# A change to a kernel

A Trainium2 kernel in Tile for eight cores. Each change is traced through the code before it is run; then its result is given, and at the end why.

## The inputs

From the reference program:

~~~python
kernel_name = 'mk_prb_d2_jaxref_r4_c83c49'
~~~

The reference program's inputs, by name, type and shape, before any split over the cores:

~~~text
L0_attn_x: bfloat16 [4, 2048, 256]
L0_attn_Wa: bfloat16 [256, 256]
L0_attn_Wx: bfloat16 [256, 256]
L0_attn_ba: bfloat16 [256]
L0_attn_bx: bfloat16 [256]
L0_attn_Lam: bfloat16 [256]
L0_ffn_Wq: bfloat16 [256, 1024]
L0_ffn_bq: bfloat16 [1024]
L0_ffn_Wk: bfloat16 [256, 1024]
L0_ffn_bk: bfloat16 [1024]
L0_ffn_Wv: bfloat16 [256, 1024]
L0_ffn_bv: bfloat16 [1024]
L0_ffn_Wr: bfloat16 [256, 16]
L0_ffn_br: bfloat16 [16]
L0_ffn_Wo: bfloat16 [256, 256]
L0_ffn_bo: bfloat16 [256]
L1_attn_W_q: bfloat16 [256, 256]
L1_attn_b_q: bfloat16 [256]
L1_attn_W_k: bfloat16 [256, 256]
L1_attn_b_k: bfloat16 [256]
L1_attn_W_v: bfloat16 [256, 256]
L1_attn_b_v: bfloat16 [256]
L1_attn_W_o: bfloat16 [256, 256]
L1_attn_b_o: bfloat16 [256]
L1_ffn_W_r: bfloat16 [256, 256]
L1_ffn_W_k: bfloat16 [256, 256]
L1_ffn_W_v: bfloat16 [256, 256]
L1_ffn_mu_r: bfloat16 [256]
L1_ffn_mu_k: bfloat16 [256]
~~~

## The kernel

This version passes the check below. Parts that the changes do not touch are left out, as marked.

~~~python
import math
from contextlib import ExitStack
import numpy as np
from concourse import bass, mybir
from concourse.masks import make_identity
F32 = mybir.dt.float32
BF = mybir.dt.bfloat16
I32 = mybir.dt.int32
U32 = mybir.dt.uint32
AF = mybir.ActivationFunctionType
OP = mybir.AluOpType
ds = bass.ds
LN8 = math.log(8.0)
def input_shard_spec():
    return {
        "L0_attn_x": (("core_a", "core_b"), None, None),
        "L0_attn_Wa": (None, "hbm"),
        "L0_attn_Wx": (None, "hbm"),
        "L0_attn_ba": ("hbm",),
        "L0_attn_bx": ("hbm",),
        "L0_attn_Lam": ("hbm",),
    }
SUM_MAX = 1e25
N_SUMS = 32 + 128
def kernel(tc, ins, outs):
    nc = tc.nc
    pid = nc.partition_id()
    masks = mask_tensors(nc)
    ins = {k: v[tuple(slice(None) for _ in v.shape)] for k, v in ins.items()}
    unsafe = emit(tc, ins, outs[0], pid, masks, False)
    with tc.If(unsafe > 0):
        emit(tc, ins, outs[0], pid, masks, True)
# ... lines 33 to 51 left out
def emit(tc, ins, out, pid, masks, safe):
    nc = tc.nc
    V, S, G, PE = nc.vector, nc.scalar, nc.gpsimd, nc.tensor
    mask_d, me_d, far_d = masks
    par = pid % 2
    b2 = (pid // 2) * 2
    partner = b2 + (1 - par)
    with ExitStack() as es:
        cp = es.enter_context(tc.sbuf_pool(name="const", bufs=1))
# ... lines 61 to 67 left out
        def psS():
            return s_pool[0].tile([128, 2, 512], F32, name="S", tag="S", bufs=3)
        def psS1():
            return s_pool[0].tile([128, 3, 512], F32, name="S1", tag="S1", bufs=2)
        def tileP():
            if s_pool[1]:
                return s_pool[2].tile([128, 3, 512], BF, name="P1", tag="P1", bufs=2 if safe else 6)
            return s_pool[2].tile([128, 2, 512], BF, name="P", tag="P", bufs=5 if safe else 9)
        def switch_spool():
            s_es.close()
            s_pool[1] = 1
            s_pool[0] = s_es.enter_context(tc.psum_pool(name="psS1", bufs=2, reuse_waits="tile"))
            s_pool[2] = s_es.enter_context(tc.sbuf_pool(name="pP1", bufs=1, reuse_waits="tile"))
        def psA():
            return pp.tile([128, 512], F32, name="acc", tag="acc", bufs=1)
        def psM(shape=(128, 512), dt=F32):
            return pp.tile(list(shape), dt, name="m", tag="m", bufs=1)
        ET = mybir.EngineType
# ... lines 86 to 88 left out
        PB = 7
        x_all = ap_.tile([128, 2, 8, 256], BF, name="x_all")
# ... lines 91 to 94 left out
        identf = cp.tile([128, 128], F32, name="identf")
        make_identity(nc, identf[:])
        ident = cp.tile([128, 128], BF, name="ident")
        V.tensor_copy(ident[:], identf[:])
        ones = cp.tile([128, 128], BF, name="ones")
        G.memset(ones[:], 1.0)
        onesf = cp.tile([128, 128], F32, name="onesf")
        G.memset(onesf[:], 1.0)
        quarter = cp.tile([128, 1], F32, name="quarter")
        G.memset(quarter[:], 0.25)
        wz = wp.tile([128, 512], BF, name="wz", tag="ts0", bufs=3)
# ... lines 106 to 109 left out
        eps = cp.tile([128, 1], F32, name="eps")
        G.memset(eps[:], 1e-5)
        rsum = cp.tile([128, N_SUMS], F32, name="rsum")
        dum = cp.tile([128, 1], F32, name="dum")
        S.activation(dum[:], eps[:], AF.Sqrt)
        hl8 = cp.tile([128, 1], F32, name="hl8")
        G.memset(hl8[:], -0.5 * LN8)
        def load(eng, name, shape, src, dt=BF):
            t = cp.tile(shape, dt, name="c_" + name)
            eng.dma_start(out=t[:], in_=src)
            return t
# ... lines 121 to 125 left out
        rgc = cp.tile([128, 3], BF, name="rgc")
# ... lines 127 to 130 left out
        Wqkv = ap_.tile([128, 3, 2, 1024], BF, name="Wqkv", tag="ev")
# ... lines 132 to 137 left out
        b3 = ap_.tile([1, 3, 1024], BF, name="b3", tag="t6")
# ... lines 139 to 143 left out
        W1k = load(nc.sync, "W1k", [128, 2, 256], k2(ins["L1_attn_W_k"][:, :]))
# ... lines 145 to 149 left out
        c1b = cp.tile([128, 5, 2], BF, name="c1b")
# ... lines 151 to 157 left out
        def newton_rstd(var, n):
            v = wp.tile([128, n], F32, name="nr_v", tag="nr_v%d" % n)
            G.tensor_scalar(v[:], var, 1e-5, None, OP.add)
            ti = wp.tile([128, n], I32, name="nr_t", tag="nr_t%d" % n)
            V.tensor_scalar(ti[:], v[:].bitcast(I32), 1, None, OP.logical_shift_right)
            y = wp.tile([128, n], F32, name="nr_y", tag="nr_y%d" % n)
            V.tensor_scalar(y[:].bitcast(I32), ti[:], -1.0, 1597463007.0, OP.mult, OP.add)
            G.tensor_scalar(v[:], v[:], -0.5, None, OP.mult)
            a = wp.tile([128, n], F32, name="nr_a", tag="nr_a%d" % n)
# ... lines 167 to 172 left out
        ab = cp.tile([128, 3], F32, name="ab")
        am = cp.tile([128, 1], F32, name="am")
        wrf = cp.tile([128, 2, 16], F32, name="wrf")
        G.tensor_copy(wrf[:], Wr[:])
        G.tensor_scalar(ab[:], rgc[:], 0.5, None, OP.mult)
        xnT = ap_.tile([128, 2, 2, 1024], BF, name="xnT", tag="t_xnT")
        xn = ap_.tile([128, 2, 8, 256], BF, name="xn", tag="t_xn")
        mv = cp.tile([128, 2, 8, 2], F32, name="mv")
        ssq = cp.tile([128, 5, 2], F32, name="ssq")
        junk = wp.tile([128, 256], BF, name="junk", tag="ts2", bufs=3)
# ... lines 183 to 186 left out
        for n in range(8):
            for t in range(2):
                if (t, n) not in on_act:
                    st = wp.tile([128, 6], F32, name="bn", tag="bn", bufs=4)
# ... lines 191 to 193 left out
        m2 = cp.tile([128, 5], F32, name="m2")
# ... lines 195 to 199 left out
        sd = cp.tile([128, 16], F32, name="sd")
        S.activation(sd[:].rearrange("p (t n) -> p t n", t=2), mv[:, :, :, 1], AF.Sqrt, bias=eps[:])
        rs = cp.tile([128, 16], F32, name="rs")
        V.reciprocal(rs[:], sd[:])
        nmr = cp.tile([128, 16], F32, name="nmr")
# ... lines 205 to 208 left out
        for t in range(2):
            for n0 in (0, 4):
                for n in range(n0, n0 + 4):
                    j = t * 8 + n
                    if n in (1, 4, 6):
# ... lines 214 to 219 left out
        for t in range(2):
            for n0 in (0, 4):
                tp = s_pool[0].tile([128, 2, 4, 128], BF, name="tpS", tag="S", bufs=3)
                for n in range(4):
                    for k in range(2):
                        PE.transpose(tp[:, k, n, :], xn[:, t, n0 + n, k * 128:(k + 1) * 128], ident[:])
                        PE.matmul(xm_ps[:, k:k + 1], lhsT=xn[:, t, n0 + n, k * 128:(k + 1) * 128],
                                  rhs=ones[:, 0:1], start=(cnt == 0 and k == 0), stop=(cnt == 15),
                                  skip_group_check=True)
                    cnt += 1
                dst = xnT[:, :, t, n0 * 128:(n0 + 4) * 128].rearrange("p k (n c) -> p k n c", n=4)
                if n0 == 0:
                    S.copy(dst, tp[:])
                else:
                    V.tensor_copy(dst, tp[:])
        tha = ap_.tile([128, 2, 1024], F32, name="tha", tag="b8a")
        thu = ap_.tile([128, 2, 2, 1024], BF, name="thu", tag="b8d")
        sqbt = ap_.tile([128, 2, 2048], BF, name="sqbt", tag="b8e")
        thx, u = thu[:, 0], thu[:, 1]
        sq, bt = sqbt[:, 0, :], sqbt[:, 1, :]
        atat = ap_.tile([128, 2, 2048], F32, name="atat", tag="b16")
        at, at2 = atat[:, 0, :], atat[:, 1, :]
        def gate(W, o, bi, t):
            ps = psS()
            for h in range(2):
                for k in range(2):
                    PE.matmul(ps[:, h, :], lhsT=W[:, k, :], rhs=xnT[:, k, t, h * 512:(h + 1) * 512],
                              start=(k == 0), stop=(k == 1))
            S.activation(o[:, t, :], ps[:].rearrange("p a b -> p (a b)"), AF.Tanh, bias=ab[:, bi:bi + 1], scale=0.5)
        G.tensor_scalar(am[:], am[:], 0.5, 0.5, OP.mult, OP.add)
        G.tensor_scalar(am[:], am[:], 1.0, None, OP.min)
        xm = cp.tile([128, 2], F32, name="xm")
# ... lines 252 to 255 left out
        rt = cp.tile([1, 64], F32, name="rt")
# ... lines 257 to 260 left out
        idx = cp.tile([1, 8], U32, name="idx")
        V.max_index(idx[:], l8, lg)
        V.tensor_scalar(rt[:, 24:25], l8[:, 0:1], -1.0, None, OP.mult)
        e16 = cp.tile([1, 16], F32, name="e16")
# ... lines 265 to 267 left out
        Wqs = cp.tile([128, 2, 4, 64], BF, name="Wqs")
        Wks = cp.tile([128, 2, 4, 64], BF, name="Wks")
        Wvs = cp.tile([128, 2, 4, 64], BF, name="Wvs")
        bsr = cp.tile([1, 3, 4, 64], BF, name="bsr")
        for j in range(2):
            V.tensor_copy(Wqs[:, :, j, :], Wq[:, :, ds(hs[j] * 64, 64)])
            V.tensor_copy(Wks[:, :, j, :], Wk[:, :, ds(hs[j] * 64, 64)])
        for j in range(4):
            G.tensor_copy(bsr[:, :, j, :], b3[:, :, ds(hs[j] * 64, 64)])
        V.reciprocal(rt[:, 26:27], rt[:, 25:26])
        V.tensor_scalar(rt[:, 27:28], rt[:, 26:27], -1.0, None, OP.mult)
# ... lines 279 to 288 left out
        for j in range(2, 4):
            V.tensor_copy(Wqs[:, :, j, :], Wq[:, :, ds(hs[j] * 64, 64)])
            V.tensor_copy(Wks[:, :, j, :], Wk[:, :, ds(hs[j] * 64, 64)])
        g_ps = psM()
        for i in range(3):
            for pr in range(2):
                PE.matmul(g_ps[:, 6 + i * 2 + pr:7 + i * 2 + pr],
                          lhsT=bsr[0:1, i, 2 * pr:2 * pr + 2, :].rearrange("p a b -> p (a b)"),
                          rhs=ones[0:1, 0:1], start=True, stop=True, skip_group_check=True)
        PE.matmul(g_ps[:, 0:4], lhsT=onesf[0:1, 0:128], rhs=g, start=True, stop=True, skip_group_check=True)
        PE.matmul(g_ps[0:64, 4:6], lhsT=onesf[0:1, 0:64], rhs=rt[:, 40:44:2], start=True, stop=True,
                  skip_group_check=True, tile_position=(0, 0))
        PE.matmul(g_ps[64:128, 4:6], lhsT=onesf[0:1, 0:64], rhs=rt[:, 41:44:2], start=True, stop=True,
                  skip_group_check=True, tile_position=(0, 64))
        gb = cp.tile([128, 12], F32, name="gb")
        V.tensor_copy(gb[:], g_ps[:, 0:12])
        gall = gb[:, 0:6]
        bsel = gb[:, 6:12].rearrange("p (a b) -> p a b", a=3)
        g2 = cp.tile([128, 2], F32, name="g2")
        V.scalar_tensor_tensor(g2[:], gall[:, 4:6], 0.125, gall[:, 4:6], OP.mult, OP.mult)
        for j in range(4):
            V.tensor_scalar(Wvs[:, :, j, :], Wv[:, :, ds(hs[j] * 64, 64)], gall[:, j:j + 1], None, OP.mult)
        QT = ap_.tile([128, 2, 1024], BF, name="QT")
        KT = ap_.tile([128, 2, 2048], BF, name="KT")
        V0 = ap_.tile([128, 16, 256], BF, name="V0")
        def projQ(pr, hlist=(0, 1)):
            for h in hlist:
                ps = psM()
                for k in range(2):
                    PE.matmul(ps[:], lhsT=Wqs[:, k, 2 * pr:2 * pr + 2, :].rearrange("p a b -> p (a b)"),
                              rhs=xnT[:, k, ds(par, 1), h * 512:(h + 1) * 512], start=(k == 0), stop=(k == 1))
                V.tensor_scalar(QT[:, pr, h * 512:(h + 1) * 512], ps[:], bsel[:, 0, pr:pr + 1], g2[:, pr:pr + 1],
                                OP.add, OP.mult)
        def projK(pr, q, ps=None):
            ps = psM() if ps is None else ps
            for k in range(2):
                PE.matmul(ps[:], lhsT=Wks[:, k, 2 * pr:2 * pr + 2, :].rearrange("p a b -> p (a b)"),
                          rhs=xnT[:, k, q // 2, (q % 2) * 512:(q % 2 + 1) * 512], start=(k == 0), stop=(k == 1))
            V.tensor_scalar(KT[:, pr, q * 512:(q + 1) * 512], ps[:], bsel[:, 1, pr:pr + 1], None, OP.add)
        def projV(kt0):
            ps = psM((128, 2, 256))
            for q in range(2):
                kt = kt0 + q
                for k in range(2):
                    PE.matmul(ps[:, q, :], lhsT=xnT[:, k, kt // 8, (kt % 8) * 128:(kt % 8 + 1) * 128],
                              rhs=Wvs[:, k, :, :].rearrange("p a b -> p (a b)"), start=(k == 0), stop=(k == 1))
            V.tensor_copy(V0[:, kt0:kt0 + 2, :], ps[:])
        at_tv = at.rearrange("p (i two) -> p two i", two=2)
        u_tv = u.rearrange("p t i -> p (t i)").rearrange("p (i two) -> p two i", two=2)
        def wide(kind, a, t):
            ps = psS()
            if kind == "V":
                pv = ps[:].rearrange("p a (b c) -> p (a b) c", b=2)
                for q in range(4):
                    kt = a + q
                    for k in range(2):
                        PE.matmul(pv[:, q, :], lhsT=xnT[:, k, kt // 8, (kt % 8) * 128:(kt % 8 + 1) * 128],
                                  rhs=Wvs[:, k, :, :].rearrange("p a b -> p (a b)"), start=(k == 0), stop=(k == 1))
                V.tensor_copy(V0[:, a:a + 4, :], pv)
# ... lines 348 to 352 left out
            V.tensor_scalar(KT[:, a, t * 1024:(t + 1) * 1024], ps[:].rearrange("p a b -> p (a b)"),
                            bsel[:, 1, a:a + 1], None, OP.add)
        projQ(0, (0,))
        wide("K", 0, 0)
# ... lines 357 to 361 left out
        for t in range(2):
            G.tensor_scalar(thx[:, t, :], thx[:, t, :], 1.0, None, OP.add)
            G.tensor_tensor(u_tv[:, t, :], thx[:, t, :], xnT[:, ds(par, 1), t, :].rearrange("p o i -> p (o i)"),
                            OP.mult)
        yt = ap_.tile([128, 2048], BF, name="yt", tag="t6")
        yown = ap_.tile([128, 1024], BF, name="yown")
        yrec = ap_.tile([128, 1024], BF, name="yrec")
        ytv = yt[:].rearrange("p (i two) -> p two i", two=2)
        RG = [list(range(8))]
        def bcast(ev, mine, rep):
            with tc.collective(replica_groups=RG, shared_outs=[ev], sems=1) as cc:
                (recv,) = cc.sems
                cc.remote_dma_broadcast_einops(ev, mine, remote_sem=recv, repeat=rep)
                cc.wait_inc(recv, 16, acquire=[ev])
        def rg_sqrt():
            S.activation(sq, at2, AF.Sqrt, bias=quarter[:], scale=-0.25)
            for _ in range(4):
                if lo:
                    pop("lo", lo)
        def rg_bt(t):
            sl = slice(t * 1024, (t + 1) * 1024)
            V.tensor_tensor(bt[:, sl], sq[:, sl], u.rearrange("p t i -> p (t i)")[:, sl], OP.mult)
        def rg_scan(q):
            sl = slice(q * 512, (q + 1) * 512)
            V.tensor_tensor_scan(yt[:, sl], at[:, sl], bt[:, sl], 0.0 if q == 0 else yt[:, q * 512 - 1:q * 512],
                                 OP.mult, OP.add)
        def rg_send():
            ysend = ap_.tile([128, 1024], BF, name="ysend", tag="b8a")
            V.tensor_copy(ysend[:], ytv[:, ds(1 - par, 1), :].rearrange("p o i -> p (o i)"))
            G.tensor_copy(yown[:], ytv[:, ds(par, 1), :].rearrange("p o i -> p (o i)"))
            yev = ap_.tile([128, 8, 1024], BF, name="yev", tag="ev", bufs=1)
            bcast(yev[:], ysend[:], "R p f -> S p R f")
            G.tensor_copy(yrec[:], yev[:, ds(partner, 1), :].rearrange("p o i -> p (o i)"))
        bvg = cp.tile([128, 2], BF, name="bvg")
        crow = cp.tile([128, 256], BF, name="crow")
        c1 = cp.tile([128, 5, 2], F32, name="c1")
        crow1 = cp.tile([1, 256], BF, name="crow1")
        FT = [cp.tile([128, 2, 256], BF, name="FT%d" % i) for i in range(3)]
        WrT, WkT, WvT = FT
        def prep_rows():
            V.tensor_tensor(bvg[:], bsel[:, 2, :], gall[:, 4:6], OP.mult)
            G.tensor_copy(c1[:], c1b[:])
            ps = psM()
            for pr in range(2):
                PE.matmul(ps[:, 0:256], lhsT=bvg[:, pr:pr + 1].broadcast_to([128, 128]), rhs=Wo[:, pr, :],
                          start=(pr == 0), stop=False, skip_group_check=True)
            PE.matmul(ps[:, 0:256], lhsT=ones[0:1, 0:128], rhs=bo[:], start=False, stop=True, skip_group_check=True)
            for k in range(2):
                PE.matmul(ps[0:1, 256:512], lhsT=c1b[:, 2, k:k + 1], rhs=W1o[:, k, :], start=(k == 0),
                          stop=(k == 1), skip_group_check=True)
            V.tensor_copy(crow[:], ps[:, 0:256])
            V.tensor_tensor(crow1[:], ps[0:1, 256:512], b1o[:], OP.add)
        def prep_w(wi):
            W, WT = (Fr, Fk, Fv)[wi], FT[wi]
            tp = psM((128, 2, 2, 128), BF)
            for dblk in range(2):
                for cblk in range(2):
                    PE.transpose(tp[:, cblk, dblk, :], W[:, dblk, cblk * 128:(cblk + 1) * 128], ident[:])
            V.tensor_scalar(WT[:].rearrange("p k (d c) -> p k d c", d=2), tp[:], 0.5 if wi == 2 else 1.0, None,
                            OP.mult)
        rexp = []
        for e in range(2):
            r_ = cp.tile([128, 4, 4, 32], BF, name="rexp%d" % e)
            G.memset(r_[:], 0.0)
            rexp.append(r_)
        L = {}
        def pB(i0):
            require("prep")
            X = psM((128, 2, 256))
            for q_ in range(2):
                i = i0 + q_
                for h, y_ in enumerate((yown, yrec)):
                    PE.matmul(X[:, q_, 128 * h:128 * h + 128], lhsT=y_[:, i * 128:(i + 1) * 128], rhs=ident[:],
                              start=True, stop=True, skip_group_check=True)
            for h, o in enumerate((par, 1 - par)):
                xh = L["x1"][:, i0:i0 + 2, ds(o * 128, 128)]
                V.tensor_tensor(xh, X[:, :, 128 * h:128 * h + 128], xh, OP.add)
        def base():
            for i0 in (0, 2, 4, 6):
                G.tensor_tensor(L["x1"][:, i0:i0 + 2, :],
                                x_all[:, ds(par, 1), i0:i0 + 2, :].rearrange("p o n c -> p (o n) c"),
                                crow[:, None, :].broadcast_to([128, 2, 256]), OP.add)
            for i0 in (0, 2):
                bg(lo, 9000 if i0 == 0 else 0, lambda i0=i0: pB(i0), ("b", 0))
        def alloc_l1():
            last["lo"] = clock[0]
            L["x1"] = ap_.tile([128, 8, 256], F32, name="x1", tag="b8d")
            L["xn1T"] = ap_.tile([128, 2, 16, 2, 64], BF, name="xn1T", tag="t_xnT")
            L["ppad"] = ap_.tile([128, 2, 1025], BF, name="ppad", tag="b8e")
            G.memset(L["ppad"][:, :, 0:1], 0.0)
            L["K1T"] = ap_.tile([128, 2, 2048], BF, name="K1T", tag="t_xn")
            L["Q1T"] = ap_.tile([128, 2, 2, 1024], BF, name="Q1T", tag="b8a")
            L["V1"] = ap_.tile([128, 16, 8, 64], BF, name="V1", tag="b16")
            V.memset(L["V1"][:, :, :, 16:48], 0.0)
            V.memset(L["V1"][:, :, :, 16:17], 1.0)
            V.memset(L["V1"][:, :, :, 32:33], 1.0)
# ... lines 458 to 462 left out
        def bg(lst, delay, fn, tag=None, slot=0):
            if not lst:
                for nm, q in queues:
                    if q is lst:
                        last[nm] = max(last.get(nm, -1e9), clock[0])
            lst.append((delay, fn, tag, slot))
        def pop(nm, q):
            fn = q.pop(0)[1]
            last[nm] = clock[0]
            fn()
        def run_bg(slot):
            for nm, q in queues[:3 + phase[0]]:
                if q and clock[0] >= last.get(nm, -1e9) + q[0][0] and q[0][3] in (slot, 2):
                    pop(nm, q)
                    break
        def require(tag):
            if tag is None:
                return
            for nm, q in queues:
                while any(t[2] == tag for t in q):
                    pop(nm, q)
        def flush(q):
            while q:
                q.pop(0)[1]()
        OnTs = {}
        pend = []
        def drain(k, most=99):
            while len(pend) > k and most > 0:
                pend.pop(0)()
                most -= 1
        def minus_rows(mr, nq, nh):
            w = 128 // nh
            pad = wp.tile([128, 4, nh, w], BF, name="pad", tag="pad", bufs=1)
# ... lines 496 to 502 left out
            nm = wp.tile([128, 512], BF, name="nm", tag="nm", bufs=1)
            V.tensor_copy(nm[:, 0:128 * nq], tp[:, 0:nq, :].rearrange("p a b -> p (a b)"))
            return nm
        def units0(c, pr):
            st = {}
            if pr == 0:
                OnTs[c] = wp.tile([128, 2, 512], BF, name="OnT", tag="OnT")
            OnT = OnTs[c]
            def row_max():
                mx = wp.tile([128, 4, 2, 2], F32, name="mx", tag="mx", bufs=1)
                for qt in range(4):
                    for hh in range(2):
                        for a in range(2):
                            s = psS()
                            q0 = c * 512 + qt * 128
                            for h in range(2):
                                PE.matmul(s[:, h, :], lhsT=QT[64 * hh:64 * hh + 64, pr, q0:q0 + 128],
                                          rhs=KT[64 * hh:64 * hh + 64, pr, (2 * a + h) * 512:(2 * a + h + 1) * 512],
                                          start=True, stop=True, tile_position=(64 * hh, 0))
                            V.tensor_reduce(mx[:, qt, hh, a:a + 1], s[:].rearrange("p a b -> p (a b)"), op=OP.max,
                                            axis=mybir.AxisListType.X)
                mr = wp.tile([128, 4, 2], F32, name="mr", tag="mr", bufs=1)
                V.tensor_tensor(mr[:], mx[:, :, :, 0], mx[:, :, :, 1], OP.max)
                st["nm"] = minus_rows(mr, 4, 2)
            def mk(kt):
                def emS():
                    if kt == 0 and safe:
                        require(("q10", "q2", "prep", "none")[2 * c + pr - 1] if c + pr else "none")
                        row_max()
                    if c + pr == 0:
                        require({8: "K2", 12: "K3"}.get(kt))
                    s = psS()
                    for hh in range(2):
                        PE.matmul(s[:, hh, :], lhsT=KT[64 * hh:64 * hh + 64, pr, kt * 128:(kt + 1) * 128],
                                  rhs=QT[64 * hh:64 * hh + 64, pr, c * 512:(c + 1) * 512], start=True, stop=not safe,
                                  tile_position=(64 * hh, 0))
                        if safe:
                            PE.matmul(s[:, hh, :], lhsT=ones[64 * hh:64 * hh + 2, 0:128],
                                      rhs=st["nm"][64 * hh:64 * hh + 2, :], start=False, stop=True,
                                      tile_position=(64 * hh, 0))
                    return s
                def emE(s):
                    P = tileP()
                    S.activation(P[:], s[:], AF.Exp)
                    tree(P)
                    return P
                def tree(P):
                    sm = st.setdefault("sm", {})
                    sm[kt] = P
                    def add(nm, a, b, lev):
                        def go():
                            o = wp.tile([128, 2, 512], BF, name="ts%d" % lev, tag="ts%d" % lev, bufs=2 if lev == 1 else 3)
                            (G if (nm == "D" and c + pr < 2) or (nm == "B" and c + pr == 1) else V).tensor_tensor(o[:], sm.pop(a)[:], sm.pop(b)[:], OP.add)
                            sm[nm] = o
                        pend.append(go)
                    for a in {1: (("A", 0, 1, 0),), 3: (("B", 2, 3, 0),), 5: (("C", 4, 5, 0), ("AB", "A", "B", 1)),
                              7: (("D", 6, 7, 0),), 9: (("E", 8, 9, 0), ("CD", "C", "D", 1)),
                              11: (("F", 10, 11, 0), ("AD", "AB", "CD", 2)), 13: (("EF", "E", "F", 1), ("G", 12, 13, 0)),
                              15: (("H", 14, 15, 0), ("GH", "G", "H", 1))}.get(kt, ()):
                        add(*a)
                def emPV(P):
                    if kt == 0:
                        st["O"] = psA()
                    if c + pr == 0:
                        require("V%d" % kt)
                    O = st["O"]
                    for hh in range(2):
                        j = 2 * pr + hh
                        PE.matmul(O[64 * hh:64 * hh + 64, :], lhsT=V0[:, kt, j * 64:(j + 1) * 64], rhs=P[:, hh, :],
                                  start=(kt == 0), stop=(kt == 15), skip_group_check=True,
                                  tile_position=(0, 64 * hh))
                    if kt == 12:
                        require(("q10", "q2", "prep", "none")[2 * c + pr])
                    if kt == 15:
                        O_sb = wp.tile([128, 512], F32, name="O_sb", tag="O_sb")
                        V.tensor_copy(O_sb[:], O[:])
                        rx = wp.tile([128, 8, 64], BF, name="rx", tag="rx")
                        def n1():
# ... lines 581 to 583 left out
                            for qt in range(4):
                                for hh in range(2):
                                    for a, nm in enumerate(("AD", "EF", "GH")):
                                        PE.matmul(nat[:, qt * 2 + hh:qt * 2 + hh + 1],
                                                  lhsT=st["sm"][nm][:, hh, qt * 128:(qt + 1) * 128],
                                                  rhs=ones[:, 0:1], start=(a == 0), stop=(a == 2),
                                                  skip_group_check=True)
                            rn = rsum[:, 16 * c + 8 * pr:16 * c + 8 * pr + 8]
                            V.reciprocal(rn, nat[:, 0:8])
                            V.tensor_copy(rx[:], rn[:, :, None].broadcast_to([128, 8, 64]))
                        def n2():
                            R = psM()
                            for qt in range(4):
                                PE.matmul(R[:, qt * 128:(qt + 1) * 128],
                                          lhsT=rx[:, 2 * qt:2 * qt + 2, :].rearrange("p a b -> p (a b)"),
                                          rhs=ident[:], start=True, stop=True, skip_group_check=True)
                            V.tensor_tensor(OnT[:, pr, :], O_sb[:], R[:], OP.mult)
                            if pr == 1:
                                last["lo"] = clock[0]
                                post0(c, OnT)
                                if c == 1:
                                    ffn(1)
                        bg(hi, 5000 if pr == 0 else 2600, n1, None, 2)
                        bg(hi, 1700, n2, None, 2)
                return emS, emE, emPV, 904
            return [mk(kt) for kt in range(16)]
        own = {}
        def post0(c, OnT):
            q = lo
            vv = wp.tile([128, 4], F32, name="vv1", tag="vv1")
            mv1 = wp.tile([128, 4, 2], F32, name="mv1", tag="mv1")
            own[c] = wp.tile([128, 2, 512], BF, name="xown", tag="xown")
            def pX(n):
# ... lines 617 to 619 left out
                X = psM((128, 2, 256))
# ... lines 621 to 628 left out
                sts = [wp.tile([128, 6], F32, name="bn", tag="bn", bufs=4) for _ in range(2)]
# ... lines 630 to 633 left out
            def pT():
                rsl.append(newton_rstd(mv1[:, :, 1], 4))
            def pTa():
                rs = rsl[0]
                for n in range(4):
                    i = 4 * c + n
                    xo = wp.tile([128, 256], BF, name="xo", tag="xo", bufs=4)
                    V.tensor_scalar(xo[:], L["x1"][:, i, :], mv1[:, n, 0:1], rs[:, n:n + 1], OP.subtract, OP.mult)
                    xos.append(xo)
            def pT2():
                tp = psM((128, 2, 4, 128), BF)
                for n in range(4):
                    for k in range(2):
                        PE.transpose(tp[:, k, n, :], xos[n][:, k * 128:(k + 1) * 128], ident[:])
                V.tensor_copy(own[c][:].rearrange("p k (n c) -> p k n c", n=4), tp[:])
                ev = ap_.tile([128, 8, 1024], BF, name="xev", tag="ev", bufs=1)
                bcast(ev[:], own[c][:].rearrange("p k i -> p (k i)"), "R p f -> S p R f")
                evs.append(ev)
            def pC():
                ev = evs[0]
                evv = ev[:].rearrange("p r (k kt j) -> p r k kt j", k=2, kt=8)
                for k in range(2):
                    for t in range(2):
                        V.tensor_copy(L["xn1T"][:, k, 8 * c:8 * c + 8, t, :],
                                      evv[:, ds(b2 + t, 1), k, :, :].rearrange("p o kt j -> p (o kt) j"))
                G.tensor_copy(L["ppad"][:, :, 1 + 512 * c:513 + 512 * c],
                              ev[:, ds(partner, 1), :].rearrange("p o (k i) -> p (o k) i", k=2))
                for h in range(2):
                    bg(lo1, 0, lambda h=h: pK(1, h), (c, 1))
                for h in range(2):
                    bg(lo1, 0, lambda h=h: pV(8 * c + 4 * h, 1), (c, 1))
            def pQ(m):
                ps = psM()
                for k in range(2):
                    PE.matmul(ps[:], lhsT=W1q[:, k, m * 128:(m + 1) * 128], rhs=own[c][:, k, :], start=(k == 0),
                              stop=(k == 1))
                qb = wp.tile([128, 512], BF, name="qb", tag="qb")
                V.tensor_scalar(qb[:], ps[:], c1[:, 0, m:m + 1], None, OP.add)
                for e in range(2):
                    V.tensor_scalar(L["Q1T"][:, m, e, c * 512:(c + 1) * 512], qb[:], me[:, e:e + 1], None, OP.mult)
            def pK(m, h):
                ps = psM()
                r0 = 8 * c + 4 * h
                for k in range(2):
                    PE.matmul(ps[:], lhsT=W1k[:, k, m * 128:(m + 1) * 128],
                              rhs=L["xn1T"][:, k, r0:r0 + 4, :, :].rearrange("p a b j -> p (a b j)"),
                              start=(k == 0), stop=(k == 1))
                V.tensor_scalar(L["K1T"][:, m, r0 * 128:(r0 + 4) * 128], ps[:], c1[:, 1, m:m + 1], None, OP.add)
            def pV(kt0, m):
                ps = psM((128, 4, 128))
                for q_ in range(4):
                    for k in range(2):
                        PE.matmul(ps[:, q_, :],
                                  lhsT=L["xn1T"][:, k, kt0 + q_, :, :].rearrange("p b j -> p (b j)"),
                                  rhs=W1v[:, k, m * 128:(m + 1) * 128], start=(k == 0), stop=(k == 1))
                psv = ps[:].rearrange("p q (j e d) -> p q j e d", j=4, e=2)
                for e in range(2):
                    V.tensor_copy(L["V1"][:, kt0:kt0 + 4, 4 * m:4 * m + 4, 48 * e:48 * e + 16], psv[:, :, :, e, :])
            xos, rsl, evs = [], [], []
            if c == 0:
                for i0 in (4, 6):
                    bg(lo1, 0, lambda i0=i0: pB(i0), ("b", 1))
            for n in (0, 2):
                bg(lo, 900 if n == 0 else 0, lambda n=n: pX(n), (c, 0), 2 - 2 * c)
            bg(lo, 0, pT, (c, 0), 1)
            bg(lo, 3600, pTa, (c, 0), 1)
            bg(lo, 2500, pT2, (c, 0), 2 - 2 * c)
            for m in range(2):
                bg(lo, 900, lambda m=m: pQ(m), (c, m))
            bg(lo, 5800 if c else 3600, pC, (c, 0), 1)
            if c == 1:
                for h in range(2):
                    bg(lo, 900 if h == 0 else 0, lambda h=h: pK(0, h), (c, 0))
                for h in range(2):
                    bg(lo, 0, lambda h=h: pV(8 * c + 4 * h, 0), (c, 0))
        def wide_k():
            require((0, 0))
            ps = psS()
            for h in range(2):
                for k in range(2):
                    PE.matmul(ps[:, h, :], lhsT=W1k[:, k, 0:128],
                              rhs=L["xn1T"][:, k, 4 * h:4 * h + 4, :, :].rearrange("p a b j -> p (a b j)"),
                              start=(k == 0), stop=(k == 1))
            S.activation(L["K1T"][:, 0, 0:1024], ps[:].rearrange("p a b -> p (a b)"), AF.Identity,
                         bias=c1[:, 1, 0:1])
        def wide_v():
            ps = psS()
            pv = ps[:].rearrange("p a (b c) -> p (a b) c", b=4)
            for kt in range(8):
                for k in range(2):
                    PE.matmul(pv[:, kt, :], lhsT=L["xn1T"][:, k, kt, :, :].rearrange("p b j -> p (b j)"),
                              rhs=W1v[:, k, 0:128], start=(k == 0), stop=(k == 1))
            drain(0)
            pv = pv.rearrange("p q (j e d) -> p q j e d", j=4, e=2)
            for e in range(2):
                V.tensor_copy(L["V1"][:, 0:8, 0:4, 48 * e:48 * e + 16], pv[:, :, :, e, :])
        def ffn(c):
            F = {}
            def f0():
                for nm, tg_ in (("xp", "ts0"), ("df", "ts0"), ("xr", "ts1"), ("xk", "ts1"), ("kk", "ts2")):
                    F[nm] = wp.tile([128, 2, 512], BF, name=nm, tag=tg_, bufs=2 if tg_ == "ts1" else 3)
                xp, df, xr, xk = F["xp"], F["df"], F["xr"], F["xk"]
                G.tensor_copy(xp[:], L["ppad"][:, :, ds(512 * c + par, 512)])
                G.tensor_tensor(df[:], own[c][:], xp[:], OP.subtract)
                for k in range(2):
                    for dst, mu in ((xk, 4), (xr, 3)):
                        G.tensor_scalar(dst[:, k, :], df[:, k, :], c1[:, mu, k:k + 1], None, OP.mult)
                        G.tensor_tensor(dst[:, k, :], dst[:, k, :], xp[:, k, :], OP.add)
            def fk(d):
                xk, kk = F["xk"], F["kk"]
                ps = psM()
                for k in range(2):
                    PE.matmul(ps[:], lhsT=WkT[:, k, d * 128:(d + 1) * 128], rhs=xk[:, k, :], start=(k == 0),
                              stop=(k == 1))
                V.tensor_scalar(kk[:, d, :], ps[:], 0.0, None, OP.max)
                G.tensor_tensor(kk[:, d, :], kk[:, d, :], kk[:, d, :], OP.mult)
            ths = {}
            def fr(n):
                rp = psM((128, 2, 256))
                for q_ in range(2):
                    tk = slice((n + q_) * 128, (n + q_ + 1) * 128)
                    for k in range(2):
                        PE.matmul(rp[:, q_, :], lhsT=F["xr"][:, k, tk], rhs=WrT[:, k, :], start=(k == 0), stop=(k == 1))
                th = wp.tile([128, 2, 256], BF, name="th", tag="th", bufs=1)
                V.tensor_copy(th[:], rp[:])
                ths[n] = th
            def fr2(n):
                th = ths[n]
                S.activation(th[:], th[:], AF.Tanh, scale=0.5)
                ths[n] = th
            def fv(n):
# ... lines 765 to 769 left out
                f = wp.tile([128, 2, 256], F32, name="f", tag="f", bufs=1)
# ... lines 771 to 786 left out
        CH = [(0, 512), (512, 384), (896, 128)]
        Ons = {}
        def units1(ci, m, e):
# ... lines 790 to 792 left out
            if gi == 0:
                Ons[ci] = wp.tile([128, 4, 512], BF, name="On", tag="On", bufs=1)
            On = Ons[ci]
            spans = [(kt, max(0, 64 * kt - q0c)) for kt in range((q0c + wc) // 64)]
            nfull = q0c // 64
            full, dg = spans[:nfull + 1], spans[nfull + 1:]
# ... lines 799 to 802 left out
            rows, cur, o = [], [], 0
            for kt, a in order:
                while a < wc:
                    w = min(wc - a, 512 - o)
                    cur.append((kt, a, o, w))
                    o += w
                    a += w
# ... lines 810 to 817 left out
            part = [b for b in banks if tot(b) < 512]
            groups = [fulls[3 * i:3 * i + 3] for i in range(len(fulls) // 3)]
            rest = fulls[3 * (len(fulls) // 3):]
            if rest:
                groups.append(rest + ([part.pop(0)] if part else []))
            while part:
                groups.append(part[:3])
                part = part[3:]
            npv = sum(len(b[1]) for gr in groups for b in gr)
            st = {"n": 0}
            seen = set()
            def row_max():
                nq = wc // 128
                mx = wp.tile([128, 4, 4, 4], F32, name="mx1", tag="mx1", bufs=1)
                V.memset(mx[:], -3e38)
                for qt in range(nq):
                    i = q0c // 128 + qt
                    for kb in range(i // 2 + 1):
                        w = min(512, 256 * (i + 1) - 512 * kb)
                        for j0 in (0, 2):
                            s = psS1()
                            for j in (j0, j0 + 1):
                                PE.matmul(s[:, j - j0, 0:w], lhsT=Q1T[32 * j:32 * j + 32, m, e, i * 128:(i + 1) * 128],
                                          rhs=K1T[32 * j:32 * j + 32, m, kb * 512:kb * 512 + w], start=True,
                                          stop=True, tile_position=(32 * j, 0))
                            if kb == i // 2:
                                V.tensor_tensor(s[:, 0:2, w - 256:w], s[:, 0:2, w - 256:w],
# ... lines 845 to 847 left out
                mr = wp.tile([128, 4, 4], F32, name="mr1", tag="mr1", bufs=1)
                V.tensor_reduce(mr[:], mx[:], op=OP.max, axis=mybir.AxisListType.X)
                st["nm"] = minus_rows(mr, 4, 4)
            def mk(ui, gr):
                def view(t):
                    ws = [tot(b) for b in gr]
                    if all(w == ws[0] for w in ws):
                        return t[:, 0:len(gr), 0:ws[0]]
                    return t[:].rearrange("p a b -> p (a b)")[:, 0:sum(ws)]
                def emS():
# ... lines 858 to 861 left out
                    s = psS1()
                    mx = max(len(b[1]) for b in gr)
                    for si in range(mx):
                        for bi, (j, sp) in enumerate(gr):
                            if si < len(sp):
                                kt, a, o, w = sp[si]
                                PE.matmul(s[:, bi, o:o + w],
                                          lhsT=K1T[32 * j:32 * j + 32, m, kt * 128:(kt + 1) * 128],
# ... lines 870 to 879 left out
                def emE(s):
                    P = tileP()
# ... lines 882 to 899 left out
                def emPV(P):
                    if ui == 0:
                        st["O"] = psA()
                    O = st["O"]
                    mx = max(len(b[1]) for b in gr)
                    for si in range(mx):
                        for bi, (j, sp) in enumerate(gr):
                            if si < len(sp):
                                kt, a, o, w = sp[si]
                                st["n"] += 1
                                PE.matmul(O[32 * j:32 * j + 32, a:a + w],
                                          lhsT=V1[:, kt, 4 * m + j, 32 * e:32 * e + 32], rhs=P[:, bi, o:o + w],
                                          start=(j not in seen), stop=(st["n"] > npv - 4), skip_group_check=True,
                                          tile_position=(0, 32 * j))
                                seen.add(j)
                    if ui == len(groups) - 1:
                        norm1(ci, m, e, O, On)
                cols = sum(tot(b) for b in gr)
                return emS, emE, emPV, cols * 0.833 + 51
            return [mk(ui, gr) for ui, gr in enumerate(groups)]
        def count_good(a, b):
            ge = wp.tile([128, b - a], F32, name="ge", tag="ge%d" % a, bufs=1)
            good = wp.tile([128, 1], F32, name="good", tag="good%d" % a, bufs=1)
            V.tensor_scalar(ge[:], rsum[:, a:b], 1.0 / SUM_MAX, None, OP.is_ge)
            V.scalar_tensor_tensor(ge[:], rsum[:, a:b], SUM_MAX, ge[:], OP.is_le, OP.mult, accum_out=good[:])
            return good
        def sums_ok(ob):
            goodb = wp.tile([128, 1], BF, name="goodb", tag="goodb", bufs=1)
            V.tensor_tensor(goodb[:], flag["early"][:], flag["late"][:], OP.add)
            tot = psM()
            PE.matmul(tot[:, 0:1], lhsT=ones[:], rhs=goodb[:], start=True, stop=True)
            V.tensor_scalar(ob, tot[:, 0:1].broadcast_to([128, 2]), 128.0 * N_SUMS, None, OP.is_lt)
        flag = {}
        def finish(i, addends):
            n = len(addends)
            last_one = i == 7 and not safe
            w = 256 * n + (2 if last_one else 0)
            ob = wp.tile([128, 512], BF, name="ob", tag="ob", bufs=3)
# ... lines 938 to 941 left out
            if i == 4:
                ev = ap_.tile([128, 8, 512], BF, name="oev4", tag="ev", bufs=1)
            else:
                ev = ap_.tile([128, 8 * 258], BF, name="oev", tag="oev", bufs=2)
                ev = ev[:, 0:8 * w].rearrange("p (r f) -> p r f", r=8)
            bcast(ev[:], ob[:, 0:w], "R p f -> S p R f")
            if last_one:
                fl = wp.tile([1, 1], F32, name="fl", tag="fl", bufs=1)
                V.tensor_reduce(fl[:], ev[0:1, :, 256], op=OP.max, axis=mybir.AxisListType.X)
                fi = wp.tile([1, 1], I32, name="fi", tag="fi", bufs=1)
# ... lines 952 to 961 left out
        def norm1(ci, m, e, O, On):
# ... lines 963 to 965 left out
            O_sb = wp.tile([128, 512], BF, name="O_sb", tag="O_sb1")
            V.tensor_copy(O_sb[:, 0:wc], O[:, 0:wc])
            x1 = L["x1"]
            def n1():
                nat = psM()
                for qt in range(nq):
                    PE.matmul(nat[:, qt * 4:qt * 4 + 4], lhsT=O_sb[:, qt * 128:(qt + 1) * 128],
                              rhs=ident[:, 16 * (1 - e):128:32], start=True, stop=True, skip_group_check=True)
                r0 = 32 + 16 * (q0c // 128) + 4 * nq * gi
                rn = rsum[:, r0:r0 + 4 * nq].rearrange("p (a b) -> p a b", b=4)
                V.reciprocal(rn, nat[:, 0:4 * nq].rearrange("p (a b) -> p a b", b=4))
                V.tensor_copy(rexp[e][:, 0:nq, :, 16 * e:16 * e + 16],
                              rn[:, :, :, None].broadcast_to([128, nq, 4, 16]))
            def n2():
                R = psM()
                for qt in range(nq):
                    PE.matmul(R[:, qt * 128:(qt + 1) * 128],
                              lhsT=rexp[e][:, qt, :, :].rearrange("p a b -> p (a b)"), rhs=ident[:],
                              start=True, stop=True, skip_group_check=True)
                V.tensor_tensor(On[:, gi, 0:wc], O_sb[:, 0:wc], R[:, 0:wc], OP.mult)
                if ci == 2 and not safe:
                    if gi == 0:
                        flag["early"] = count_good(0, N_SUMS - 16)
                    elif gi == 3:
                        flag["late"] = count_good(N_SUMS - 16, N_SUMS)
            def pj(n, w):
# ... lines 992 to 994 left out
                X = psM((128, 2, 256))
                for q_ in range(w):
# ... lines 997 to 1000 left out
                    if ci == 0 or gi == 2:
                        PE.matmul(X[:, q_, :], lhsT=ones[0:1, 0:128], rhs=crow1[:], start=False, stop=True)
                i = q0c // 128 + n
                if gi == 2 or ci == 0:
# ... lines 1005 to 1023 left out
            bg(lo, 0, lambda q_=q_: projK(1, q_), "q10")
        bg(lo, 0, lambda: projQ(0, (1,)), "q2")
        bg(lo, 0, lambda: projQ(1, (1,)), "q2")
        bg(lo, 0, prep_rows, "prep")
        for wi in range(3):
            bg(lo, 0, lambda wi=wi: prep_w(wi), "prep")
        bg(hi, 6500, rg_sqrt, "rg", 1)
        for t in range(2):
            bg(hi, 1800, lambda t=t: rg_bt(t), "rg", 1)
        for q_ in range(4):
            bg(hi, 1000, lambda q_=q_: rg_scan(q_), "rg", 1)
        bg(hi, 0, rg_send, "rg", 1)
        bg(hi, 1800, lambda: (require("prep"), alloc_l1(), base()), "rg", 1)
        last["hi"] = 0.0
        U0 = []
        for c in range(2):
            for pr in range(2):
                U0 += units0(c, pr)
        if safe:
            def run_all():
                while any(q for _, q in queues):
                    nm, q = next((nm, q) for nm, q in queues if q)
                    pop(nm, q)
            def one(un):
                P = un[1](un[0]())
                drain(0)
                un[2](P)
                run_all()
            for un in U0:
                one(un)
            wide_k()
            wide_v()
            switch_spool()
            for ci in range(len(CH)):
                for m in range(2):
                    for e in range(2):
                        for un in units1(ci, m, e):
                            one(un)
            return None
        Ss, Pq = {}, {}
        n0 = len(U0)
        for i in range(3):
            Ss[i] = U0[i][0]()
        U1 = []
        S1 = {}
        for p in range(n0 // 2):
            for i in (2 * p, 2 * p + 1):
                Pq[i] = U0[i][1](Ss.pop(i))
                clock[0] += U0[i][3]
            for i in (2 * p + 3, 2 * p + 4):
                if i < n0:
                    Ss[i] = U0[i][0]()
            if 2 * p + 2 == n0:
                for i in (2 * p, 2 * p + 1):
                    U0[i][2](Pq.pop(i))
                wide_k()
                wide_v()
                switch_spool()
                for m in range(2):
# ... lines 1083 to 1089 left out
            for i in (2 * p, 2 * p + 1):
                if i in Pq:
                    U0[i][2](Pq.pop(i))
            if p % 8 == 7:
                drain(2, 2)
            run_bg(1)
            drain(2 if 2 * p + 2 < n0 else 0, 2 if 2 * p + 2 < n0 else 99)
        i = 0
        nch = 1
        Pq1 = {}
        while i < len(U1):
            Pc = U1[i][1](S1.pop(i))
            clock[0] += U1[i][3]
            if i + 2 >= len(U1) and nch < len(CH):
                for m in range(2):
                    for e in range(2):
                        U1 += units1(nch, m, e)
                nch += 1
            if i + 2 < len(U1):
                S1[i + 2] = U1[i + 2][0]()
            Pq1[i] = Pc
# ... lines 1111 to 1114 left out
            i += 1
        U1[-1][2](Pq1.pop(len(U1) - 1))
        assert not lo and not lo2
        while hi or lo:
# ... lines 1119 to 1122 left out
~~~

## The check

Each version is built for the chip and then run in the instruction-level simulator with its race detector on. The run must end, and the outputs must be finite and agree with the reference within bounds. A version can fail by a data race, a semaphore race, a deadlock, NaN or inf, wrong values, a read of memory that it has not written, or a refusal by the build. The simulator fills memory that was never written with NaN and refuses most reads of bytes that still belong to an earlier tile. Tile gives a tile its slot at its first write; tiles of one tag take their slots in the order in which the code first writes them, while other ready work may be reordered; a deadlock over slots is found when the kernel is built.

## Change 1, to the kernel above

~~~diff
--- before.py
+++ after.py
@@ -308,6 +308,10 @@
         V.scalar_tensor_tensor(g2[:], gall[:, 4:6], 0.125, gall[:, 4:6], OP.mult, OP.mult)
         for j in range(4):
             V.tensor_scalar(Wvs[:, :, j, :], Wv[:, :, ds(hs[j] * 64, 64)], gall[:, j:j + 1], None, OP.mult)
+        bvg = cp.tile([128, 2], BF, name="bvg")
+        V.tensor_tensor(bvg[:], bsel[:, 2, :], gall[:, 4:6], OP.mult)
+        c1 = cp.tile([128, 5, 2], F32, name="c1")
+        G.tensor_copy(c1[:], c1b[:])
         QT = ap_.tile([128, 2, 1024], BF, name="QT")
         KT = ap_.tile([128, 2, 2048], BF, name="KT")
         V0 = ap_.tile([128, 16, 256], BF, name="V0")
@@ -392,15 +396,11 @@
             yev = ap_.tile([128, 8, 1024], BF, name="yev", tag="ev", bufs=1)
             bcast(yev[:], ysend[:], "R p f -> S p R f")
             G.tensor_copy(yrec[:], yev[:, ds(partner, 1), :].rearrange("p o i -> p (o i)"))
-        bvg = cp.tile([128, 2], BF, name="bvg")
         crow = cp.tile([128, 256], BF, name="crow")
-        c1 = cp.tile([128, 5, 2], F32, name="c1")
         crow1 = cp.tile([1, 256], BF, name="crow1")
         FT = [cp.tile([128, 2, 256], BF, name="FT%d" % i) for i in range(3)]
         WrT, WkT, WvT = FT
         def prep_rows():
-            V.tensor_tensor(bvg[:], bsel[:, 2, :], gall[:, 4:6], OP.mult)
-            G.tensor_copy(c1[:], c1b[:])
             ps = psM()
             for pr in range(2):
                 PE.matmul(ps[:, 0:256], lhsT=bvg[:, pr:pr + 1].broadcast_to([128, 128]), rhs=Wo[:, pr, :],
@@ -652,9 +652,11 @@
             def pC():
                 ev = evs[0]
                 evv = ev[:].rearrange("p r (k kt j) -> p r k kt j", k=2, kt=8)
+                if c == 0:
+                    L["ev0"] = evv
                 for k in range(2):
                     for t in range(2):
-                        V.tensor_copy(L["xn1T"][:, k, 8 * c:8 * c + 8, t, :],
+                        G.tensor_copy(L["xn1T"][:, k, 8 * c:8 * c + 8, t, :],
                                       evv[:, ds(b2 + t, 1), k, :, :].rearrange("p o kt j -> p (o kt) j"))
                 G.tensor_copy(L["ppad"][:, :, 1 + 512 * c:513 + 512 * c],
                               ev[:, ds(partner, 1), :].rearrange("p o (k i) -> p (o k) i", k=2))
@@ -709,11 +711,14 @@
         def wide_k():
             require((0, 0))
             ps = psS()
+            psv = ps[:].rearrange("p a (kt t j) -> p (a kt) t j", kt=4, t=2)
             for h in range(2):
-                for k in range(2):
-                    PE.matmul(ps[:, h, :], lhsT=W1k[:, k, 0:128],
-                              rhs=L["xn1T"][:, k, 4 * h:4 * h + 4, :, :].rearrange("p a b j -> p (a b j)"),
-                              start=(k == 0), stop=(k == 1))
+                for t in range(2):
+                    for k in range(2):
+                        PE.matmul(psv[:, 4 * h:4 * h + 4, t, :], lhsT=W1k[:, k, 0:128],
+                                  rhs=L["ev0"][:, ds(b2 + t, 1), k, 4 * h:4 * h + 4, :].rearrange(
+                                      "p o kt j -> p (o kt) j"),
+                                  start=(k == 0), stop=(k == 1), skip_group_check=True)
             S.activation(L["K1T"][:, 0, 0:1024], ps[:].rearrange("p a b -> p (a b)"), AF.Identity,
                          bias=c1[:, 1, 0:1])
         def wide_v():
@@ -1039,6 +1044,7 @@
         for c in range(2):
             for pr in range(2):
                 U0 += units0(c, pr)
+        n0 = len(U0)
         if safe:
             def run_all():
                 while any(q for _, q in queues):
@@ -1049,10 +1055,12 @@
                 drain(0)
                 un[2](P)
                 run_all()
-            for un in U0:
+            for un in U0[0:n0 // 2]:
                 one(un)
             wide_k()
             wide_v()
+            for un in U0[n0 // 2:]:
+                one(un)
             switch_spool()
             for ci in range(len(CH)):
                 for m in range(2):
@@ -1061,7 +1069,6 @@
                             one(un)
             return None
         Ss, Pq = {}, {}
-        n0 = len(U0)
         for i in range(3):
             Ss[i] = U0[i][0]()
         U1 = []
~~~

### Trace

1. Hunks in order.
 - (a) `bvg` and `c1` move up, with the two instructions that write them, to just after the `Wvs` loop. Pool `const`; no shape changes.
 - (b) The tile lines and the two writes leave the area around `prep_rows`.
 - (c) `pC` stores `L["ev0"] = evv` when `c == 0`, and its four copies into `L["xn1T"]` move from VectorE to GpSimd. Tag `ev`, one slot.
 - (d) `wide_k` reads `L["ev0"]` in place of `xn1T`: 8 matmuls become 16 of a quarter bank each way, into one `S` tile (two banks).
 - (e) `n0` is set earlier. The safe path runs `U0[0:n0 // 2]`, then `wide_k`, `wide_v`, then the second half.
 - (f) The later `n0` line goes.

2. Hunk (a)/(b): are the sources written by then? `bvg` reads `bsel` and `gall`, both views of `gb`, written by `V.tensor_copy(gb[:], g_ps[:, 0:12])` a few lines above; `g2` already reads `gall[:, 4:6]` just before. `c1` reads `c1b`, declared far above; its loads are in left-out lines that directly follow its tile. The readers of `c1` (`pQ`, `pK`, `wide_k`, `ffn`) and of `bvg` (`prep_rows`) all come later. Both names are still bound once in `emit`, before any closure that reads them is called. The `c1` copy is an SBUF-to-SBUF GpSimd cast, and `bvg` is [128, 2] against [128, 2]. Nothing is open here except the unseen `c1b` loads, whose place precedes the copy.

3. Hunk (c), engine legality. Source `evv[:, ds(b2 + t, 1), k, :, :]` is SBUF bf16, [128, 8, 64] after the rearrange. The destination `xn1T[:, k, 8c:8c+8, t, :]` is SBUF, [128, 8, 64]. GpSimd cannot touch PSUM, by the Trainium skill's PSUM page, but neither side is PSUM. The dynamic index on GpSimd: the next line already uses `ds(partner, 1)`, and `partner = b2 + (1 - par)`, so an expression of `b2` is evaluated on that engine.

4. Neighbours on GpSimd. The `ppad` copy that follows already waits for the same broadcast, so four copies ahead of it add no new kind of wait. Could a Pool-to-Pool stale read arise between cores? Readers of `xn1T` are PE matmuls (`pK`, `pV`, `wide_v`), ordered by the semaphores generated from tile accesses. `ppad` and `xn1T` are different tiles.

5. Hunk (d), shapes. `ps` is [128, 2, 512]; "p a (kt t j)" with kt=4, t=2 leaves j = 64. Strides: a 512, kt 128, t 64, j 1. Since 4·128 = 512, (a kt) merges to 8 steps of 128. For h=0, t=0 the output is kt 0..3: columns 0-63, 128-191, 256-319, 384-447 of bank 0. For h=0, t=1 it is the remaining columns of bank 0. For h=1, kt 4..7 starts at element 512, bank 1. Each matmul stays in one bank, 256 columns. The moving operand is [128, 4, 64] against an output of [128, 4, 64]; the contraction is 128 rows of `W1k[:, k, 0:128]`.

6. Values: `xn1T[:, k, kt, t, j]` was `evv[:, b2+t, k, kt, j]` for c=0, and the old column was kt·128 + t·64 + j. The new output position is the same. For kt=5, t=1, j=3: 5·128+64+3 = 707 both ways. The activation then writes `K1T[:, 0, 0:1024]` with 1024 columns, all written.

7. Written-bits: does the second `start` in a bank spoil the first group? Order in bank h: t0k0 (clears, writes), t0k1 (adds), t1k0 (clears the whole bank's bits, writes its own columns), t1k1 (adds where bits of the t1 columns are set). The Trainium skill's PSUM page says the clear touches bits and not data, over the whole 2 KiB bank × quadrants written. The t0 group has had both terms before t1k0, so it loses no partial sum. Interleaving k outside t would have lost it; the loop nest has k innermost. All four read the same `ev` tile and `W1k`, so none becomes ready ahead of the others through its operands, and the skill states that MATMULs start and complete in program order. A strided output is also described there as setting bits only on its addressed columns.

8. Dynamic index on TensorE: `projQ` already uses `ds(par, 1)` in a moving operand, so register offsets are used there. `b2 + t` is an expression of the same `pid`. Lines after `ET` are left out and are not guessed at.

9. The main question: does `L["ev0"]` still own the `ev` slot when `wide_k` reads it? Tiles of the tag, in code order: `Wqkv`, `yev`, `xev` (c=0), `xev` (c=1), `oev4`. `xev` for c=1 is first written by `pT2` of `post0(1)`. Fast path: `post0(1)` is called in `n2` of units0(1,1), put on `hi` by `emPV` at kt == 15. That is unit 63. With n0 = 64, p = 31, `2*p + 2 == n0`: the loop calls `U0[62][2]`, `U0[63][2]`, then `wide_k()` at once, with no `run_bg` between. `wide_k` calls `require((0, 0))`, which pops only queues holding that tag. The `hi` items from `units0` carry None, and a lingering "rg" does not match. So `n2` is not popped, and `xev` for c=1 comes after.

10. Is `L["ev0"]` set by then? `pC` of c=0 has tag `(0, 0)` on `lo`, so either it ran earlier or `require((0, 0))` pops it. Its enqueuer, `post0(0)`, comes from `n2` of unit 31's group on `hi`, which the passing code needs equally before `wide_k` reads `xn1T`.

11. Peers writing into the slot: the PE matmuls are accessors of the first `xev`, so its release waits for them; the next `xev`'s ready to its peers follows that release. `cc.wait_inc(recv, 16, acquire=[ev])` precedes all readers, PE included. Does the longer life close a cycle? The `wide_k` matmuls read only the c=0 broadcast and `W1k`; the c=1 broadcast needs `own[1]`, traced after `wide_k`. The direction is one way.

12. Hunk (e), safe path. U0 is built c outer, pr inner, 16 each: `U0[0:32]` is c=0. `one` ends with `run_all`, which empties every queue: by the end of unit 31, `n1`, `n2`, `post0(0)`, `pT2`, `pC` and "rg" with `alloc_l1` have all run. So `ev0`, `K1T`, `V1` and `xn1T` exist. Had `wide_k` stayed after all of U0, the c=1 `xev` would own the slot; the split puts it before unit 63. `psS()` still uses the first pool, since `switch_spool()` remains after the second half. The second half uses `QT`, `KT`, `V0`, and c=1 writes K1T columns from 1024 and V1 kt from 8, so the early results are not overwritten. `pend` is drained each unit.

13. `n0` is now above `if safe`, so both paths see it. No tile grew, so space is unchanged.

14. Weighing: no fault follows from the printed lines. The riskiest new access is the PE read of `L["ev0"]`, whose slot is reused by `post0(1)`; the fast path closes it with `wide_k()` directly after the last `U0[i][2](Pq.pop(i))`, and the safe path with `for un in U0[0:n0 // 2]:`. The forecast is a pass, with residual doubt in the unseen lines.

Verdict before the run: it passes the check (chance of passing: 88 in 100).

### Result

The version passed the check.

## Why change 1 passed

A near version deadlocked:

~~~text
concourse.bass_interp.DeadlockException: Deadlock detected!
Tile xev_5950 (needed by I-5951, InstRemoteDMABroadcastHostgenTriggerAnt from kernel.py::376) is waiting for a slot of tag 'ev' of pool 'act' (bufs=1); all of that tag's slots are held by xev_5249.
If the tiles on a line above must be live at the same time, raise bufs= for their tag or give some of them another tag.
Core 0, ins I-5953, InstRemoteDMABroadcastHostgenTriggerAnt from kernel.py::378 deadlocked waiting for instruction I-5951, InstRemoteDMABroadcastHostgenTriggerAnt from kernel.py::376 to complete in instruction I-5953
[cut]
~~~

From that version to this one:

~~~diff
--- before.py
+++ after.py
@@ -1045,4 +1045,5 @@
             for pr in range(2):
                 U0 += units0(c, pr)
+        n0 = len(U0)
         if safe:
             def run_all():
@@ -1055,8 +1056,10 @@
                 un[2](P)
                 run_all()
-            for un in U0:
+            for un in U0[0:n0 // 2]:
                 one(un)
             wide_k()
             wide_v()
+            for un in U0[n0 // 2:]:
+                one(un)
             switch_spool()
             for ci in range(len(CH)):
@@ -1067,5 +1070,4 @@
             return None
         Ss, Pq = {}, {}
-        n0 = len(U0)
         for i in range(3):
             Ss[i] = U0[i][0]()
~~~

The risk is the life of `L["ev0"]`. Tag `ev` is made with `bufs=1`, so the c = 0 `xev` must have all its reads done before the c = 1 `xev` can be first written. The change adds a late reader of the first one: the `wide_k` matmuls.

On the fast path `wide_k()` follows `U0[i][2](Pq.pop(i))` for the last units directly. The `n2` of the last unit, which calls `post0(1)`, is still queued, so the c = 1 broadcast comes after the read.

On the safe path `one(un)` ends in `run_all()`, which empties every queue. With `for un in U0:` the last unit would run `post0(1)` and its `pT2`, which asks for the second `xev`, before `wide_k()` is reached. The slot then waits for a read that is written later. The near version's message shows that shape: `xev_5950` waits for tag `ev`, held by `xev_5249`. It does not name the late reader; the safe-path hunk that separates the versions points to `wide_k`.

`for un in U0[0:n0 // 2]:` puts `wide_k()` after the c = 0 units, and `for un in U0[n0 // 2:]:` brings `post0(1)` afterwards. The rule is the one slot of the tag, from the code and the message.

On a chip. No chip run of this version is shown, and a pass in the simulator leaves that open.

The trace in hindsight. The forecast was right. Step 12 decided it: it named the old order as the one in which "the c=1 `xev` would own the slot", and steps 9 and 11 closed the fast path.

Step 12 is loose on one point: "would own the slot". In the near version `xev_5950` never got the slot; `xev_5249` held it and the build deadlocked.

Step 1 has a false count: "16 of a quarter bank each way". The old loop had 4 matmuls of 512 columns, the new one has 8 of 256, half a bank each.

Steps 2 and 8 touched left-out lines (the `c1b` loads, the lines after `ET`). The pass settles those two doubts for the simulator, and the slot order on both paths.

To carry over. When a change makes a later function read a one-slot tile directly, check on every path, the fallback included, that this read is written before the code that first writes the tag's next tile.
